# A change to a kernel

A Trainium2 kernel in raw Bass. Each change is traced through the code before it is run; then its result is given, and at the end why.

## The inputs

From the reference program:

~~~python
kernel_name = 'mk_flamingo_gated_d4_seqx_r4_a23e6f'
~~~

The reference program's inputs, by name, type and shape:

~~~text
x: float32 [8, 256, 256]
ctx_1024: float32 [8, 256, 256]
mask_BxS2_bf1: bool [8, 256]
g_xattn: float32 [4]
g_ffn: float32 [4]
L0_ffn_w_gate: float32 [704, 256]
L0_ffn_w_up: float32 [704, 256]
L0_ffn_w_down: float32 [256, 704]
L1_xattn_Wq: float32 [256, 1024]
L1_xattn_Wk: float32 [256, 1024]
L1_xattn_Wv: float32 [256, 1024]
L1_xattn_Wo: float32 [1024, 256]
L1_xattn_bo: float32 [256]
L1_ffn_gate_W: float32 [8, 256]
L1_ffn_w1_e: float32 [8, 256, 1024]
L1_ffn_w3_e: float32 [8, 256, 1024]
L1_ffn_w2_e: float32 [8, 1024, 256]
L1_ffn_w1_s: float32 [8, 256, 128]
L1_ffn_w3_s: float32 [8, 256, 128]
L1_ffn_w2_s: float32 [8, 128, 256]
L2_xattn_W_out: float32 [256, 256]
L2_xattn_b_out: float32 [256]
L2_ffn_w_gate: float32 [768, 256]
L2_ffn_w_up: float32 [768, 256]
L2_ffn_w_down: float32 [256, 768]
L3_ffn_w_gate: float32 [1024, 256]
L3_ffn_w_up: float32 [1024, 256]
L3_ffn_w_down: float32 [256, 1024]
~~~

## The kernel

This version passes the check below. Parts that the changes do not touch are left out, as marked.

~~~python
from contextlib import ExitStack
import concourse.bass as bass
from concourse import mybir
P = 128
F32 = mybir.dt.float32
F32R = mybir.dt.float32r
BF16 = mybir.dt.bfloat16
U32 = mybir.dt.uint32
I32 = mybir.dt.int32
U8 = mybir.dt.uint8
ALU = mybir.AluOpType
ACT = mybir.ActivationFunctionType
AX = mybir.AxisListType
B, S, D = 8, 256, 256
TILES = B * S // P
KD = D // P
# ... lines 17 to 20 left out
class Chain:
    def __init__(self, sem, per):
        self.sem, self.per = sem, per
    def turn(self, eng, n):
        self.eng, self.n, self.j = eng, n, 0
        return self
    def link(self, ins):
# ... lines 28 to 30 left out
        self.eng.wait_ge(self.sem, self.n * self.per + self.j)
# ... lines 32 to 34 left out
    def sb(self, name, shape, dt=F32):
        return self.ctx.enter_context(self.nc.sbuf_tensor(name, shape, dt))
    def sem(self, name):
        return self.ctx.enter_context(self.nc.semaphore(name))
# ... lines 39 to 57 left out
    def sb(self, name, shape, dt=F32):
        return self.ctx.enter_context(self.nc.sbuf_tensor(f"{self.name}_{name}", shape, dt))
    def ps(self, name, shape, dt=F32):
        return self.ctx.enter_context(self.nc.psum_tensor(f"{self.name}_{name}", shape, dt))
    def sem(self, name):
        self.sems.append(self.nc.alloc_semaphore(f"{self.name}_{name}"))
        return self.sems[-1]
def pipeline(eng, n, front, back):
    front(0, 0)
    front(1, 1)
    back(0, 0)
    front(2, 0)
    back(1, 1)
    with eng.Fori(0, (n - 4) // 2) as i:
        front(2 * i + 3, 1)
        back(2 * i + 2, 0)
        front(2 * i + 4, 0)
        back(2 * i + 3, 1)
    front(n - 1, 1)
    back(n - 2, 0)
    back(n - 1, 1)
def schedule(eng, n, steps):
    most = max(lag for lag, _ in steps)
    def turn(u, par):
        for lag, step in steps:
            if not isinstance(u, int) or 0 <= u - lag < n:
                step(u - lag, (par - lag) % 2)
    first = most + 2 + most % 2
    for u in range(first):
        turn(u, u % 2)
    with eng.Fori(0, (n - first) // 2) as i:
        turn(2 * i + first, 0)
# ... lines 90 to 95 stand in the diff
        self.stats = st.sb("ln_stats", [P, 2, 6])
        self.mv = st.sb("ln_mean_var", [P, 2, 2])
        self.rstd = st.sb("ln_rstd", [P, 2])
        self.stats_ready = st.sem("ln_stats_ready")
# ... lines 100 to 102 left out
        self.done = st.sem("ln_done")
    def vector_stats(self, dve, t, par, x_done=None):
# ... lines 105 to 118 left out
    def gpsimd_all(self, pool):
        with pool.Fori(0, TILES // 2) as i:
            self.gpsimd_rstd(pool, 2 * i, 0)
            self.gpsimd_rstd(pool, 2 * i + 1, 1)
    def vector_apply(self, dve, t, par):
        dve.wait_ge(self.rstd_ready, t + 1)
        self.nc.vector.tensor_scalar(self.core.xn[:, t, :], self.core.x[:, t, :], self.mv[:, par, 0:1],
                                     self.rstd[:, par:par + 1], ALU.subtract, ALU.mult).then_inc(self.done, 1)
# ... lines 127 to 129 left out
def later(t):
    return not isinstance(t, int) or t >= 2
def transpose_weights(nc, pe, act, parts, ps, ident, ready, filled, copied):
    for g, (blocks, out) in enumerate(parts):
# ... lines 134 to 140 left out
        else:
            act.wait_ge(filled, g + 1)
            nc.scalar.activation(out, ps[:, g % 2, 0:len(blocks) * P], ACT.Copy).then_inc(copied, 1)
# ... lines 144 to 146 left out
        self.ps = [st.ps(f"{name}{k}", [P, 512]) for k in range(n)]
        self.filled = [st.sem(f"{name}{k}_filled") for k in range(n)]
        self.empty = [st.sem(f"{name}{k}_empty") for k in range(n)]
class Walk:
    def __init__(self, banks, eng):
        self.banks, self.eng = banks, eng
# ... lines 153 to 161 left out
    def fill(self):
        k, n = use = self.use()
        if not isinstance(n, int) or n > 1:
            self.eng.wait_ge(self.banks.empty[k], n - 1)
        return self.banks.ps[k], self.banks.filled[k], use
    def drain(self):
        use = self.use()
        self.when_filled(use)
        return self.banks.ps[use[0]], self.banks.empty[use[0]]
    def when_filled(self, use):
        self.eng.wait_ge(self.banks.filled[use[0]], use[1])
    def when_read(self, use):
        self.eng.wait_ge(self.banks.empty[use[0]], use[1])
    def when_all_read(self):
        for k in range(self.banks.n):
            self.eng.wait_ge(self.banks.empty[k], self.base[k] + self.count[k])
    def loop(self, i, per):
        each = [len(range(k, per, self.banks.n)) for k in range(self.banks.n)]
        before = [b + c for b, c in zip(self.base, self.count)]
# ... lines 181 to 185 left out
def stage_load(nc, core, ins):
    with ExitStack() as ctx:
        st = Stage(nc, ctx, "load")
# ... lines 189 to 208 left out
        def _(pool):
            nc.gpsimd.memset(core.minus_half[:, :], -0.5).then_inc(const_a, 1)
            nc.gpsimd.memset(core.eps[:, :], LN_EPS)
            nc.gpsimd.memset(core.ident[:, :], 0.0).then_inc(const_a, 1)
# ... lines 213 to 226 left out
def load_batches(sp, core, ins, xs, xs_in, xs_free, cs, cs_in, cs_free):
    ctx_tiles = ins["ctx_1024"].rearrange("b (h p) d -> p b h d", p=P)
# ... lines 229 to 240 left out
def stage_fast_attention(nc, core, ins):
    TEMP = 32.0
    tg = core.tg[:, 0:1]
    with ExitStack() as ctx:
        st = Stage(nc, ctx, "fa")
        norm = Norm(core, st)
        xs = st.sb("q", [P, 2, 2, D])
        cs = st.sb("kv", [P, 2, 2, D])
# ... lines 249 to 252 left out
        total, rtot = st.sb("total", [P, 2, KD]), st.sb("rtot", [P, 2, KD])
        ps_t = st.ps("ps_t", [P, 2, KD, S])
        ps_s = st.ps("ps_s", [P, 2, KD, D])
        ps_o = st.ps("ps_o", [P, 2, 2, D])
        xs_in = [st.sem(f"xs_in{j}") for j in range(2)]
        cs_in = [st.sem(f"cs_in{j}") for j in range(2)]
# ... lines 259 to 270 left out
        def _(pe):
# ... lines 272 to 288 left out
            def back(b, par):
                pe.wait_ge(attn_ready, KD * (b + 1))
                pe.wait_ge(vt_ready, b + 1)
                if reused(b):
                    pe.wait_ge(x_done, 2 * (b - 1))
                for h in range(2):
                    for ct in range(KD):
                        last = nc.tensor.matmul(ps_o[:, par, h, :], vT[:, par, ct, h * P:(h + 1) * P],
                                                attn_n[:, par, ct, :], start=(ct == 0), stop=(ct == KD - 1))
                last.then_inc(out_ps, 1)
# ... lines 299 to 323 left out
        def _(dve):
# ... lines 325 to 341 left out
            def back(b, par):
                dve.wait_ge(out_ps, b + 1)
                for h in range(2):
                    residual(nc, dve, core, tg, ps_o[:, par, h, :], 2 * b + h, x_done)
                for h in range(2):
                    norm.vector_stats(dve, 2 * b + h, h, x_done)
# ... lines 348 to 354 left out
    def __init__(self, nc, st, name, width, bufs=2):
        self.nc, self.width = nc, width
        nb = width // self.BLOCK
        self.amax, self.scale = st.sb(f"{name}_amax", [P, bufs, nb]), st.sb(f"{name}_scale", [P, bufs, nb])
# ... lines 359 to 387 left out
    def gpsimd(self, pool, n, par, dst, dst_free=None):
# ... lines 389 to 400 left out
def stage_fp4_ffn(nc, core, ins):
    tg = core.tg[:, 4:5]
    FF = ins["L0_ffn_w_gate"].shape[0]
    FT = -(-FF // P)
    FP = FT * P
    HALF = FF // 2
    with ExitStack() as outer:
# ... lines 408 to 416 left out
            ps = st.ps("ps", [P, 2, 4 * P])
# ... lines 418 to 465 left out
        with ExitStack() as ctx:
# ... lines 467 to 470 left out
            xT = st.sb("xT", [P, 2, KD, P])
# ... lines 472 to 474 left out
            ps_x = st.ps("ps_x", [P, 512])
            ps_g = st.ps("ps_g", [P, 2, 512])
# ... lines 477 to 488 left out
                def turn_x(t, par):
                    pe.wait_ge(quant.ready, t + 1)
                    if not isinstance(t, int) or t >= 1:
                        pe.wait_ge(xT_ready, t)
                    for kt in range(KD):
                        last = nc.tensor.transpose(ps_x[:, kt * P:(kt + 1) * P], xq[:, par, kt * P:(kt + 1) * P],
                                                   core.ident[:, :])
                    last.then_inc(x_ps, 1)
# ... lines 497 to 529 left out
            def _(act):
                nc.scalar.preload_act_table(ACT.Silu)
                def copy_x(t, par):
                    act.wait_ge(x_ps, t + 1)
                    if later(t):
                        act.wait_ge(gu_ps, 2 * (t - 1))
                    nc.scalar.activation(xT[:, par, :, :].rearrange("p k n -> p (k n)"), ps_x[:, 0:D], ACT.Copy
                                         ).then_inc(xT_ready, 1)
# ... lines 538 to 552 left out
            def _(dve):
                def front(t, par):
                    for c in range(2):
                        dve.wait_ge(silu_done, 2 * t + c + 1)
                        nc.vector.tensor_tensor(h[:, c, :], sg[:, c, :], ps_u[:, c, 0:HALF], ALU.mult
                                                ).then_inc(h_ready, 1)
                        dve.wait_ge(h_ready, 2 * t + c + 1)
                        quanth.vector(dve, 2 * t + c, c, h[:, c, :])
                def back(t, par):
                    dve.wait_ge(out_ps, t + 1)
                    residual(nc, dve, core, tg, ps_o[:, 0:D], t, x_done)
                    norm.vector_stats(dve, t, par, x_done)
# ... lines 565 to 570 left out
            def _(pool):
# ... lines 572 to 574 left out
                def front(t, par):
                    for c in range(2):
                        quanth.gpsimd(pool, 2 * t + c, c, hq[:, par, c * HALF:(c + 1) * HALF],
                                      (h_ps, 2 * (t - 1)) if later(t) else None)
                def back(t, par):
                    norm.gpsimd_rstd(pool, t, par)
                schedule(pool, TILES, ((5, back), (2, front), (0, ahead)))
def stage_cross_attention(nc, core, ins):
# ... lines 583 to 590 left out
    with ExitStack() as ctx:
        st = Stage(nc, ctx, "ca")
# ... lines 593 to 598 left out
        xs, cs = st.sb("xs", [P, 2, D]), st.sb("cs", [P, 2, D])
        xT, cT = st.sb("xT", [P, KD, S]), st.sb("cT", [P, KD, S])
# ... lines 601 to 609 left out
        main, turned = Banks(st, "main", 4), Banks(st, "turned", 2)
        ps_av = [st.ps(f"av{k}", [P, 512]) for k in range(2)]
        w_in = [st.sem(f"w_in{j}") for j in range(4)]
        small_in, const, mask_ready, bias_ready = st.sem("small_in"), st.sem("const"), st.sem("mask_ready"), st.sem("bias_ready")
        bias_added = st.sem("bias_added")
        xs_in, cs_in = st.sem("xs_in"), st.sem("cs_in")
# ... lines 616 to 638 left out
            ctx_tiles = ins["ctx_1024"].rearrange("b (h p) d -> p b h d", p=P)
# ... lines 640 to 751 left out
        def _(act):
# ... lines 753 to 757 left out
            act.wait_ge(const, 1)
            def project(b):
# ... lines 760 to 771 left out
                for h in range(2):
                    for c in range(2):
                        ps, empty = wm.drain()
                        nc.scalar.activation(v[:, h, c * 512:(c + 1) * 512], ps[:, :], ACT.Copy).then_inc(empty, 1)
# ... lines 776 to 857 left out
        def _(pool):
            nc.gpsimd.memset(qT[:, :, :, :], 0.0).then_inc(const, 1)
            pool.wait_ge(bias_ready, 1)
            with pool.Fori(0, TILES) as t:
                nc.gpsimd.tensor_tensor(core.x[:, t, :], core.x[:, t, :], bias[:, :], ALU.add).then_inc(bias_added, 1)
            norm.gpsimd_all(pool)
def stage_moe(nc, core, ins):
    E = ins["L1_ffn_gate_W"].shape[0]
    F = ins["L1_ffn_w1_e"].shape[2]
    TOP = 2
    NS = ins["L1_ffn_w1_s"].shape[0]
# ... lines 869 to 875 stand in the diff
        keep = Stage(nc, outer, "moe")
        slot = keep.sb("slot", [P, TILES, TOP], U32)
        gate = keep.sb("gate", [P, TILES, TOP])
        shared_gate = keep.sb("shared_gate", [P, 1])
        table = keep.sb("table", [1, E + 2], I32)
        with ExitStack() as ctx:
# ... lines 882 to 884 left out
            xs, xT = st.sb("xs", [P, 2, 2, D]), st.sb("xT", [P, 2, KD, S])
# ... lines 886 to 888 left out
            ex, total, rtotal = st.sb("ex", [P, TILES, E]), st.sb("total", [P, TILES]), st.sb("rtotal", [P, TILES])
# ... lines 890 to 894 left out
            both = st.sb("both", [P, TILES, E], BF16)
            before = st.sb("before", [P, P], BF16)
# ... lines 897 to 899 left out
            tiles = st.sb("tiles", [P, 4, E])
            starts = st.sb("starts", [P, 5, E + 1])
            place = st.sb("place", [P, 3, TILES, E])
            picked, slot_f = st.sb("picked", [P, TOP, TILES, E]), st.sb("slot_f", [P, TILES, TOP])
            table_f = st.sb("table_f", [1, E + 2])
# ... lines 905 to 911 stand in the diff
            both_ready, counts_ps, slots_ready = st.sem("both_ready"), st.sem("counts_ps"), st.sem("slots_ready")
            cleared, plain_in = st.sem("cleared"), st.sem("plain_in")
            steps = Chain(st.sem("steps"), 200)
            block = ctx.enter_context(nc.Block())
            @block.sync
            def _(sp):
                sp.dma_start(gw[:, :], ins["L1_ffn_gate_W"]).then_inc(gw_in, 16)
                def load(t, par):
                    if later(t):
                        sp.wait_ge(x_ps, t - 1)
                    sp.dma_start(xs[:, par, :, :], core.xn[:, bass.ds(2 * t, 2), :]).then_inc(xs_in[par], 16)
                load(0, 0)
                load(1, 1)
                with sp.Fori(0, B // 2 - 1) as i:
                    load(2 * i + 2, 0)
                    load(2 * i + 3, 1)
                sp.dma_start(x_list[0:TILES * P, :].rearrange("(t p) d -> p t d", p=P), core.xn[:, :, :]
                             ).then_inc(plain_in, 16)
                sp.wait_ge(const, 1)
# ... lines 931 to 938 left out
            def _(pe):
                pe.wait_ge(gw_in, 16)
                for kt in range(KD):
                    last = nc.tensor.transpose(ps_g[:, kt * E:(kt + 1) * E], gw[:, kt * P:(kt + 1) * P],
                                               core.ident[0:E, 0:E])
                last.then_inc(gw_ps, 1)
                def front(t, par):
                    pe.wait_ge(xs_in[par], 16 * (t // 2 + 1))
                    if later(t):
                        pe.wait_ge(xT_ready, t - 1)
                    for kt in range(KD):
                        for m in range(2):
                            last = nc.tensor.transpose(ps_x[par][:, kt * S + m * P:kt * S + (m + 1) * P],
                                                       xs[:, par, m, kt * P:(kt + 1) * P], core.ident[:, :])
                    last.then_inc(x_ps, 1)
                def back(t, par):
                    pe.wait_ge(xT_ready, t + 1)
                    for m in range(2):
                        for kt in range(KD):
                            last = nc.tensor.matmul(ps_l[:, bass.ds((2 * t + m) * E, E)],
                                                    xT[:, par, kt, m * P:(m + 1) * P], gwT[:, kt, :],
                                                    start=(kt == 0), stop=(kt == KD - 1))
                    last.then_inc(logits_ps, 1)
# ... lines 962 to 964 left out
                pe.wait_ge(const, 5)
                flat = both[:, :, :].rearrange("p t e -> p (t e)")
                nc.tensor.matmul(ps_r[:, 0:TILES * E], before[:, :], flat, start=True, stop=True)
                nc.tensor.matmul(ps_t[:, 0:TILES * E], ones[:, :], flat, start=True, stop=True).then_inc(counts_ps, 1)
            @block.scalar
            def _(act):
# ... lines 971 to 974 left out
                def copy(t, par):
# ... lines 976 to 978 left out
                    nc.scalar.activation(xT[:, par, :, :].rearrange("p k n -> p (k n)"), ps_x[par][:, :], ACT.Copy
                                         ).then_inc(xT_ready, 1)
# ... lines 981 to 988 left out
            def _(pool):
                nc.gpsimd.memset(zeros[:, :], 0.0).then_inc(const, 1)
                nc.gpsimd.memset(ones[:, :], 1.0).then_inc(const, 1)
                nc.gpsimd.memset(before[:, :], 0.0).then_inc(const, 1)
                nc.gpsimd.iota(iota_i[:, :], pattern=[[1, E]], base=0, channel_multiplier=0).then_inc(const, 1)
                pool.wait_ge(const, 4)
                nc.gpsimd.affine_select(out=before[:, :], in_=before[:, :], compare_op=ALU.is_ge, fill=1.0,
                                        base=0, pattern=[[-1, P]], channel_multiplier=1).then_inc(const, 1)
            @block.vector
            def _(dve):
                link = steps.turn(dve, 0).link
                dve.wait_ge(const, 4)
# ... lines 1001 to 1061 left out
def moe_experts(nc, core, ins, x_list, y_list, table, slot):
    E = ins["L1_ffn_gate_W"].shape[0]
    F = ins["L1_ffn_w1_e"].shape[2]
    SEGMENTS, FT = E + 1, F // P
    FH = FT // 2
    with ExitStack() as ctx:
        st = Stage(nc, ctx, "me")
# ... lines 1069 to 1071 left out
        xT = st.sb("xT", [P, KD, P])
# ... lines 1073 to 1075 left out
        ps_g, ps_u = ([st.ps(f"ps_{n}{c}", [P, 512]) for c in range(2)] for n in "gu")
        ps_x, ps_y = st.ps("ps_x", [P, 512]), st.ps("ps_y", [P, 512])
        w_in = [st.sem(f"w_in{j}") for j in range(2)]
        x_in, x_ps, xT_ready = st.sem("x_in"), st.sem("x_ps"), st.sem("xT_ready")
# ... lines 1080 to 1088 left out
        def _(sp):
# ... lines 1090 to 1098 left out
            def load_x(t):
                sp.dma_start(x_tile[:, :], x_tiles[:, t, :]).then_inc(x_in, 16)
# ... lines 1101 to 1132 left out
        def _(pe):
            def turn_x(t):
                pe.wait_ge(x_in, 16 * (t + 1))
                for kt in range(KD):
                    last = nc.tensor.transpose(ps_x[:, kt * P:(kt + 1) * P], x_tile[:, kt * P:(kt + 1) * P],
                                               core.ident[:, :])
                last.then_inc(x_ps, 1)
# ... lines 1140 to 1177 left out
        def _(act):
            nc.scalar.preload_act_table(ACT.Silu)
            def copy_x(t):
                act.wait_ge(x_ps, t + 1)
                nc.scalar.activation(xT[:, :, :].rearrange("p k n -> p (k n)"), ps_x[:, 0:D], ACT.Copy
                                     ).then_inc(xT_ready, 1)
# ... lines 1184 to 1229 left out
        st = Stage(nc, ctx, "mc")
# ... lines 1231 to 1272 left out
def stage_local_attention(nc, core, ins):
# ... lines 1274 to 1281 left out
    with ExitStack() as ctx:
        st = Stage(nc, ctx, "la")
# ... lines 1284 to 1289 left out
        xs = st.sb("xs", [P, 2, 4, D])
        xT = st.sb("xT", [P, 2, KD, S])
# ... lines 1292 to 1300 left out
        scores, turned, av, misc = Banks(st, "scores", 4), Banks(st, "turned", 2), Banks(st, "av", 1), Banks(st, "misc", 1)
        small_in, const, const2 = st.sem("small_in"), st.sem("const"), st.sem("const2")
        bias_ready, bias_added = st.sem("bias_ready"), st.sem("bias_added")
        xs_in, vw_in = [[st.sem(f"{n}{j}") for j in range(2)] for n in ("xs_in", "vw_in")]
# ... lines 1305 to 1368 left out
        def _(pe):
# ... lines 1370 to 1404 left out
            def turn(b, par, nb):
                n = UNITS * b + nb
                uses.clear()
                for k in range(2):
                    pe.wait_ge(e_ready, 2 * n + k + 1)
                    ps, filled, use = wt.fill()
                    uses.append(use)
                    for j in range(4):
                        last = nc.tensor.transpose(ps[:, j * P:(j + 1) * P], e[:, nb % 2, k, j * P:(j + 1) * P],
                                                   core.ident[:, :])
                    last.then_inc(filled, 1)
            def back(b, par, nb):
# ... lines 1417 to 1444 left out
        def _(act):
# ... lines 1446 to 1461 left out
            def front(b, par, nb):
                n = UNITS * b + nb
                ws.skip(2)
                for k in range(2):
                    act.wait_ge(s_ready, 2 * n + k + 1)
                    nc.scalar.activation(e[:, nb % 2, k, :], e[:, nb % 2, k, :], ACT.Exp).then_inc(e_ready, 1)
            def turn(b, par, nb):
                n = UNITS * b + nb
                wa.skip(1)
                for k in range(2):
                    ps, empty = wt.drain()
                    if k == 0 and not (first_uses(b) and n < 2):
                        act.wait_ge(av.filled[0], n - 1)
                    nc.scalar.activation(eT[:, nb % 2, k, :], ps[:, :], ACT.Copy).then_inc(empty, 1)
            def final(b, par):
                ps, empty = wm.drain()
                nc.scalar.activation(aoT[:, :, :].rearrange("p k s -> p (k s)"), ps[:, :], ACT.Copy).then_inc(empty, 1)
# ... lines 1479 to 1481 left out
        def _(dve):
# ... lines 1483 to 1505 left out
            def back(b, par, nb):
# ... lines 1507 to 1533 left out
        def _(pool):
            nc.gpsimd.memset(kT[:, :, :, 0:W], 0.0).then_inc(const, 1)
            nc.gpsimd.memset(vw[:, :, :, :, 2 * DH:VC], 1.0).then_inc(const, 1)
            nc.gpsimd.memset(vw[0:W, :, 0, :, 0:2 * DH], 0.0).then_inc(const, 1)
            nc.gpsimd.memset(own[:, :], 1.0).then_inc(const, 1)
            nc.gpsimd.memset(masks[:, :, :, :], 0.0).then_inc(const, 1)
            pool.wait_ge(const, 5)
            nc.gpsimd.affine_select(out=own[:, :], in_=own[:, :], compare_op=ALU.is_ge, fill=0.0, base=0,
                                    pattern=[[-DH, 8]], channel_multiplier=1).then_inc(const, 1)
            pool.wait_ge(const, 6)
            nc.gpsimd.affine_select(out=own[:, :], in_=own[:, :], compare_op=ALU.is_ge, fill=0.0, base=DH - 1,
                                    pattern=[[DH, 8]], channel_multiplier=-1).then_inc(const, 1)
            for h in range(2):
                pool.wait_ge(const, 7 + h)
                half = masks[h * W:(h + 1) * W, :, :, :]
                nc.gpsimd.affine_select(out=half, in_=half, compare_op=ALU.is_ge, fill=NEG, base=W,
                                        pattern=[[0, 2], [0, 4], [-1, P]], channel_multiplier=1).then_inc(const, 1)
            pool.wait_ge(const, 9)
            nc.gpsimd.memset(masks[:, 0, :, 0:W], NEG).then_inc(const2, 1)
            nc.gpsimd.tensor_copy(ident16[:, :], core.ident[:, :]).then_inc(const2, 1)
# ... lines 1554 to 1559 left out
            def spread(b, par, nb):
# ... lines 1561 to 1565 left out
                for kt in range(KD):
                    last = nc.gpsimd.tensor_tensor(
                        qd[:, nb % 2, kt, :, :].rearrange("p j (h q) -> p (j h) q", h=2),
                        xT[:, par, kt, W * nb:W * (nb + 1)].unsqueeze(1).broadcast_to([P, 8, W]),
# ... lines 1570 to 1577 left out
                for h in range(2):
                    norm.gpsimd_rstd(pool, 2 * b + h, h)
            pool.wait_ge(bias_ready, 1)
            with pool.Fori(0, TILES) as t:
# ... lines 1582 to 1597 stand in the diff
        keep = Stage(nc, outer, "if")
        wT = keep.sb("wT", [P, 2, KD, FF])
        wdT = keep.sb("wdT", [P, FT, D])
        scal = keep.sb("scal", [P, 24])
        magic = keep.sb("magic", [P, 1])
        gate, up = keep.sb("gate", [P, TILES, FF]), keep.sb("up", [P, TILES, FF])
        with ExitStack() as ctx:
# ... lines 1605 to 1607 left out
            N = FT * D
# ... lines 1609 to 1611 left out
            ps = st.ps("ps", [P, 2, 512])
# ... lines 1613 to 1618 left out
            for w in range(2):
                for kt in range(KD):
                    for r0 in range(0, FT, 3):
# ... lines 1622 to 1624 left out
            for kt in range(FT):
                parts.append(([wq[2][:, r * FF + kt * P:r * FF + (kt + 1) * P] for r in range(2)], wdT[:, kt, :]))
# ... lines 1627 to 1671 left out
def int_gate_up(nc, core, wT, scal, gate, up):
    FF = gate.shape[2]
    HALF = FF // 2
    with ExitStack() as ctx:
        st = Stage(nc, ctx, "ig")
        xr, xi = st.sb("xr", [P, 2, D]), st.sb("xi", [P, 2, D])
        xT = st.sb("xT", [P, 2, KD, P])
        tile_max, all_max, most = st.sb("tile_max", [P, 2, 4]), st.sb("all_max", [P, 4]), st.sb("most", [P, 2])
        reach = st.sb("reach", [P, 2])
        ps_x = st.ps("ps_x", [P, 512])
        ps = [st.ps(f"ps{j}", [P, 512]) for j in range(4)]
        cleared, scaled, x_ready, x_ps, xT_ready = (st.sem(n) for n in ("cleared", "scaled", "x_ready", "x_ps",
# ... lines 1684 to 1688 left out
        def _(pe):
            def turn_x(t, par):
                pe.wait_ge(x_ready, t + 1)
                if not isinstance(t, int) or t >= 1:
                    pe.wait_ge(xT_ready, t)
                for kt in range(KD):
                    last = nc.tensor.transpose(ps_x[:, kt * P:(kt + 1) * P], xi[:, par, kt * P:(kt + 1) * P],
                                               core.ident[:, :])
                last.then_inc(x_ps, 1)
            def gate_up(t, par):
                pe.wait_ge(xT_ready, t + 1)
# ... lines 1700 to 1711 left out
        def _(act):
            def copy_x(t, par):
                act.wait_ge(x_ps, t + 1)
                if later(t):
                    act.wait_ge(mm, 4 * (t - 1))
                nc.scalar.activation(xT[:, par, :, :].rearrange("p k n -> p (k n)"), ps_x[:, 0:D], ACT.Copy
                                     ).then_inc(xT_ready, 1)
# ... lines 1719 to 1759 left out
def int_gating(nc, core, scal, magic, gate, up):
    FF = gate.shape[2]
    SIG = 65536.0
    for phase in range(2):
        with ExitStack() as ctx:
# ... lines 1765 to 1796 left out
            def _(dve):
# ... lines 1798 to 1834 left out
                if phase == 0:
                    link(nc.vector.tensor_scalar(scal[:, 10:11], scal[:, 2:3], 1.0 / SIG, None, ALU.mult))
                    unit, scale, to_int = scal[:, 10:11], scal[:, 8:9], scal[:, 9:10]
                else:
                    link(nc.vector.tensor_scalar(scal[:, 11:12], scal[:, 8:9], scal[:, 3:4], None, ALU.mult))
                    unit, scale, to_int = scal[:, 11:12], scal[:, 12:13], scal[:, 13:14]
# ... lines 1841 to 1847 left out
            def _(pool):
                def body(t, par):
                    if phase == 0:
                        pool.wait_ge(si_ready, t + 1)
                        other = d[:, par, :]
                    else:
                        pool.wait_ge(gi_ready, t + 1)
                        other = up[:, t, :]
                    nc.gpsimd.tensor_tensor(gate[:, t, :], gi[:, par, :], other, ALU.mult).then_inc(product, 1)
# ... lines 1857 to 1860 left out
def int_down(nc, core, tg, wdT, scal, magic, gate):
    FF = gate.shape[2]
    FT = FF // P
    with ExitStack() as ctx:
        st = Stage(nc, ctx, "id")
# ... lines 1866 to 1874 left out
        def _(act):
            def front(t, par):
                if later(t):
                    act.wait_ge(h_ready, t - 1)
                nc.scalar.activation(a[:, par, :], gate[:, t, :], ACT.Identity, scale=scal[:, 13:14],
                                     bias=magic[:, :]).then_inc(a_ready, 1)
            def back(t, par):
                for c in range(2):
                    act.wait_ge(h_ps, 2 * t + c + 1)
                    if later(t):
                        act.wait_ge(out_ps, t - 1)
                    nc.scalar.activation(hT[:, par, 3 * c:3 * c + 3, :].rearrange("p k n -> p (k n)"),
                                         ps_h[c][:, 0:3 * P], ACT.Copy).then_inc(hT_ready, 1)
            schedule(act, TILES, ((0, front), (2, back)))
        @block.tensor
        def _(pe):
            def front(t, par):
                pe.wait_ge(h_ready, t + 1)
                if not isinstance(t, int) or t >= 1:
                    pe.wait_ge(hT_ready, 2 * t)
                for c in range(2):
                    for j in range(3):
                        f = 3 * c + j
                        last = nc.tensor.transpose(ps_h[c][:, j * P:(j + 1) * P], h[:, par, f * P:(f + 1) * P],
                                                   core.ident[:, :])
                    last.then_inc(h_ps, 1)
            def back(t, par):
                if later(t):
                    pe.wait_ge(x_done, t - 1)
                for c in range(2):
                    pe.wait_ge(hT_ready, 2 * t + c + 1)
                    for j in range(3):
                        f = 3 * c + j
                        last = nc.tensor.matmul(ps_o[par][:, 0:D], hT[:, par, f, :], wdT[:, f, :],
                                                start=(f == 0), stop=(f == FT - 1))
                last.then_inc(out_ps, 1)
            schedule(pe, TILES, ((2, front), (3, back)))
        @block.vector
        def _(dve):
            def front(t, par):
                dve.wait_ge(a_ready, t + 1)
                if later(t):
                    dve.wait_ge(h_ps, 2 * (t - 1))
                nc.vector.tensor_scalar(h[:, par, :], a[:, par, :], MAGIC, QMAX, ALU.subtract, ALU.min
                                        ).then_inc(h_ready, 1)
            def back(t, par):
                dve.wait_ge(out_ps, t + 1)
                residual(nc, dve, core, scal[:, 16:17], ps_o[par][:, 0:D], t, x_done)
                norm.vector_stats(dve, t, par, x_done)
            schedule(dve, TILES, ((1, front), (3, back), (4, lambda t, par: norm.vector_apply(dve, t, par))))
# ... lines 1925 to 1927 left out
def stage_scan(nc, core, ins):
    TB = 16
    NBLK = S // TB
    LR = 1.0 / D
# ... lines 1932 to 1936 left out
    with ExitStack() as outer:
# ... lines 1938 to 1941 left out
        scan_products(nc, core, ins, gd, gdiag, p0, gp, LR, TB)
        scan_steps(nc, core, gdiag, p0, gp, y_all, LR, TB)
        scan_output(nc, core, y_all)
def scan_products(nc, core, ins, gd, gdiag, p0, gp, LR, TB):
    NBLK = S // TB
    with ExitStack() as ctx:
# ... lines 1948 to 1964 stand in the diff
                rows = gd[b, :].rearrange("(k r) -> k r", k=NBLK)[:, 0:TB * S].rearrange("k (s t) -> k s t", t=S)
                sp.dma_start(gdiag[:, b, :, :], rows[:, :, 0:TB]).then_inc(diag_out, 16)
# ... lines 1967 to 2033 stand in the diff
    C = KD * B
    with ExitStack() as ctx:
        st = Stage(nc, ctx, "ss")
        g = st.sb("g", [P, 2, B, TB, TB])
# ... lines 2038 to 2042 left out
        part = st.sb("part", [P, 2, C])
# ... lines 2044 to 2060 left out
        def blocks(eng, body):
            body(0, 0)
            body(1, 1)
            with eng.Fori(0, NBLK // 2 - 2) as i:
# ... lines 2065 to 2074 left out
        def _(sp):
            def body(k, par):
                if later(k):
                    sp.wait_ge(v_ready, TB * (k - 1))
                sp.dma_start(g[:, par, :, :, :].rearrange("p b s t -> p (b s t)"),
                             gdiag.rearrange("k b s t -> k (b s t)")[bass.ds(k, 1), :].rearrange("o n -> (o n)")
                             .partition_broadcast(P)).then_inc(g_in[par], 16)
            blocks(sp, body)
        @block.scalar
        def _(act):
            nc.scalar.preload_act_table(ACT.Sigmoid)
            def body(k, par):
                if later(k):
                    act.wait_ge(y_stored, k - 1)
                for j in range(TB):
                    act.wait_ge(v_ready, TB * k + j + 1)
                    nc.scalar.activation(y[:, par, :, j], v[:, :, j], ACT.Sigmoid).then_inc(y_ready, 1)
            blocks(act, body)
        @block.vector
        def _(dve):
# ... lines 2095 to 2101 left out
            def first_v(k, par):
                for lo, hi, done in ((0, 2, v_ready), (2, TB, v_all)):
                    if isinstance(k, int) and k == 0:
                        ins = nc.vector.tensor_copy(by_batch(v[:, :, :])[:, :, :, lo:hi], p0[:, :, :, lo:hi])
                    else:
                        ins = nc.vector.tensor_tensor(
# ... lines 2108 to 2110 left out
                    ins.then_inc(done, 1)
# ... lines 2112 to 2145 left out
            def body(k, par):
# ... lines 2147 to 2170 left out
        def _(pool):
# ... lines 2172 to 2186 left out
            def body(k, par):
# ... lines 2188 to 2212 left out
        def _(pe):
            for n in range(1, NBLK):
                par = n % 2
                def products(s, h):
# ... lines 2217 to 2230 left out
                for h in range(KD):
                    nc.tensor.transpose(ps_z[h][:, 0:P], z[:, h * B:(h + 1) * B, :].rearrange("p b t -> p (b t)"),
                                        core.ident[:, :]).then_inc(z_ps, 1)
# ... lines 2234 to 2237 left out
def scan_output(nc, core, y_all):
    tg = core.tg[:, 3:4]
    with ExitStack() as ctx:
        st = Stage(nc, ctx, "so")
        norm = Norm(core, st)
        ps = [st.ps(f"ps{j}", [P, 512]) for j in range(4)]
# ... lines 2244 to 2246 left out
        def _(pe):
            for t in range(TILES):
# ... lines 2249 to 2251 left out
                for h in range(KD):
                    last = nc.tensor.transpose(ps[t % 4][:, h * P:(h + 1) * P],
                                               y_all[:, h, b, half * P:(half + 1) * P], core.ident[:, :])
                last.then_inc(y_ps, 1)
        @block.vector
        def _(dve):
            def front(t, j):
                dve.wait_ge(y_ps, t + 1)
                residual(nc, dve, core, tg, ps[j][:, 0:D], t, x_done)
                norm.vector_stats(dve, t, j % 2, x_done)
            def back(t, j):
                norm.vector_apply(dve, t, j % 2)
            front(0, 0)
            with dve.Fori(0, TILES // 4 - 1) as i:
                for j in range(4):
                    front(4 * i + j + 1, (j + 1) % 4)
                    back(4 * i + j, j)
            for t in range(TILES - 4, TILES):
                if t + 1 < TILES:
                    front(t + 1, (t + 1) % 4)
                back(t, t % 4)
        @block.gpsimd
        def _(pool):
            norm.gpsimd_all(pool)
# ... lines 2276 to 2282 stand in the diff
        keep = Stage(nc, outer, "bf")
        wT = keep.sb("wT", [P, 2, KD, FF], BF16)
        wdT = keep.sb("wdT", [P, FT, D], BF16)
        ident16 = keep.sb("ident16", [P, P], BF16)
        magic = keep.sb("magic", [P, 2])
        wscale = keep.sb("wscale", [P, 3])
        xmax, xr, xs = (keep.sb(n, [P, TILES]) for n in ("xmax", "xr", "xs"))
        c_up = keep.sb("c_up", [P, TILES])
        c_out = keep.sb("c_out", [P, 1])
        with ExitStack() as ctx:
# ... lines 2293 to 2299 stand in the diff
            steps = Chain(st.sem("steps"), 40)
            ones_ready, summed, reduced, clipped, tern_ready, filled, copied = (st.sem(n) for n in (
                "ones_ready", "summed", "reduced", "clipped", "tern_ready", "filled", "copied"))
            block = ctx.enter_context(nc.Block())
            parts, ready = [], []
            for w in range(2):
                for kt in range(KD):
                    for r0 in range(0, FT, 4):
# ... lines 2308 to 2310 left out
            for kt in range(FT):
                parts.append(([tern[2][:, r * FF + kt * P:r * FF + (kt + 1) * P] for r in range(2)], wdT[:, kt, :]))
# ... lines 2313 to 2320 left out
            def _(dve):
                link = steps.turn(dve, 0).link
                nc.vector.memset(magic[:, 0:1], MAGIC).then_inc(ones_ready, 1)
                nc.vector.memset(magic[:, 1:2], -MAGIC).then_inc(ones_ready, 1)
                nc.vector.tensor_copy(ident16[:, :], core.ident[:, :]).then_inc(ones_ready, 1)
                link(nc.vector.tensor_reduce(xmax[:, :], core.xn[:, :, :], AX.X, ALU.max, apply_absolute_value=True))
# ... lines 2327 to 2329 left out
                link(nc.vector.tensor_scalar(xs[:, :], xmax[:, :], 1.0 / AMAX, None, ALU.mult))
# ... lines 2331 to 2362 left out
def bit_tiles(nc, core, wT, wdT, ident16, magic, xr, xs, wscale, c_up, c_out):
    FF = wT.shape[3]
    FT = FF // P
    HALF = FF // 2
    AMAX = 127.0
    with ExitStack() as ctx:
        st = Stage(nc, ctx, "bt")
        xa, xi = st.sb("xa", [P, 2, D]), st.sb("xi", [P, 2, D], BF16)
        xT = st.sb("xT", [P, 2, KD, P], BF16)
# ... lines 2372 to 2376 left out
        ps_x = st.ps("ps_x", [P, 1024], BF16)
        ps_g = [st.ps(f"ps_g{c}", [P, 512]) for c in range(2)]
# ... lines 2379 to 2381 left out
        xa_ready, xi_ready, x_ps, xT_ready = (st.sem(n) for n in ("xa_ready", "xi_ready", "x_ps", "xT_ready"))
# ... lines 2383 to 2390 left out
        def _(act):
            nc.scalar.preload_act_table(ACT.Silu)
            def copy_x(t, par):
                act.wait_ge(x_ps, t + 1)
                if later(t):
                    act.wait_ge(up_ps, 2 * (t - 1))
                nc.scalar.activation(xT[:, par, :, :].rearrange("p k n -> p (k n)"), ps_x[:, 0:D], ACT.Copy
                                     ).then_inc(xT_ready, 1)
            def gate_silu(t, par):
                act.wait_ge(cg_ready, t + 1)
                for c in range(2):
# ... lines 2402 to 2404 left out
                    nc.scalar.activation(sg[:, par, c * HALF:(c + 1) * HALF], ps_g[c][:, :], ACT.Silu,
                                         scale=cg[:, par:par + 1]).then_inc(sg_ready, 1)
# ... lines 2407 to 2420 left out
        def _(pool):
            def body(t, par):
                if later(t):
                    pool.wait_ge(xi_ready, t - 1)
                nc.gpsimd.tensor_tensor(xa[:, par, :], core.xn[:, t, :],
                                        xr[:, bass.ds(t, 1)].broadcast_to([P, D]), ALU.mult).then_inc(xa_ready, 1)
                if later(t):
                    pool.wait_ge(sg_ready, 2 * (t - 1))
                nc.gpsimd.tensor_tensor(cg[:, par:par + 1], xs[:, bass.ds(t, 1)], wscale[:, 0:1], ALU.mult
                                        ).then_inc(cg_ready, 1)
# ... lines 2431 to 2471 left out
        def _(pe):
            def turn_x(t, par):
                pe.wait_ge(xi_ready, t + 1)
                if not isinstance(t, int) or t >= 1:
                    pe.wait_ge(xT_ready, t)
                for kt in range(KD):
                    last = nc.tensor.transpose(ps_x[:, kt * P:(kt + 1) * P], xi[:, par, kt * P:(kt + 1) * P],
                                               ident16[:, :])
                last.then_inc(x_ps, 1)
# ... lines 2481 to 2508 left out
def build(nc, ins, out, stages=99):
    with ExitStack() as ctx:
        core = Core(nc, ctx)
        core.x = core.sb("x_res", [P, TILES, D])
        core.xn = core.sb("x_norm", [P, TILES, D])
        core.ident = core.sb("ident", [P, P])
        core.minus_half = core.sb("minus_half", [P, 1])
        core.eps = core.sb("eps", [P, 1])
        core.carrier = core.sb("carrier", [P, CARRIERS])
        core.tg = core.sb("tanh_g", [P, 8])
# ... lines 2519 to 2523 left out
        st = Stage(nc, ctx, "store")
# ... lines 2525 to 2551 left out
~~~

## The check

Each version is built for the chip and then run in the instruction-level simulator with its race detector on. The run must end, and the outputs must be finite and agree with the reference within bounds. A version can fail by a data race, a semaphore race, a deadlock, NaN or inf, wrong values, a read of memory that it has not written, or a refusal by the build. The simulator fills memory that was never written with NaN and refuses most reads of bytes that still belong to an earlier tile.

## Change 1, to the kernel above

~~~diff
--- before.py
+++ after.py
@@ -90,6 +90,12 @@
         turn(2 * i + first + 1, 1)
     for u in range(n, n + most):
         turn(u, u % 2)
+def round_loop(eng, tiles, body):
+    body(0, 0)
+    body(1, 1)
+    with eng.Fori(0, tiles // 2 - 1) as i:
+        body(2 * i + 2, 0)
+        body(2 * i + 3, 1)
 class Norm:
     def __init__(self, core, st):
         self.core, self.nc = core, core.nc
@@ -869,7 +875,6 @@
     ALPHA = 0.5
     MAX_TILES = TILES + TOP * TILES + E
     ROWS = (MAX_TILES + 1) * P
-    FT = F // P
     x_list = nc.dram_tensor("moe_x_list", [ROWS, D], F32, kind="Internal").ap()
     y_list = nc.dram_tensor("moe_y_list", [ROWS, D], F32, kind="Internal").ap()
     with ExitStack() as outer:
@@ -905,7 +910,7 @@
             ps_x = [st.ps(f"ps_x{j}", [P, 512]) for j in range(2)]
             ps_l, ps_r, ps_t, ps_g = (st.ps(n, [P, 512]) for n in ("ps_l", "ps_r", "ps_t", "ps_g"))
             gw_in, xs_in = st.sem("gw_in"), [st.sem(f"xs_in{j}") for j in range(2)]
-            const, const_v = st.sem("const"), st.sem("const_v")
+            const = st.sem("const")
             gw_ps, gw_ready, x_ps, xT_ready, logits_ps = (st.sem(n) for n in ("gw_ps", "gw_ready", "x_ps", "xT_ready",
                                                                                "logits_ps"))
             shifted_ready, exp_done = st.sem("shifted_ready"), st.sem("exp_done")
@@ -1582,16 +1587,9 @@
                 nc.gpsimd.tensor_tensor(core.x[:, t, :], core.x[:, t, :], bias[:, :], ALU.add).then_inc(bias_added, 1)
             batches(pool, [(wm, 4)], prep, nothing, spread, nothing, final, finish)
 QMAX = 32767.0
-def round_loop(eng, tiles, body):
-    body(0, 0)
-    body(1, 1)
-    with eng.Fori(0, tiles // 2 - 1) as i:
-        body(2 * i + 2, 0)
-        body(2 * i + 3, 1)
 def stage_int_ffn(nc, core, ins):
     FF = ins["L2_ffn_w_gate"].shape[0]
     FT = FF // P
-    HALF = FF // 2
     BLOCK, WMAX = 32, 7.0
     tg = core.tg[:, 6:7]
     with ExitStack() as outer:
@@ -1948,17 +1946,29 @@
         st = Stage(nc, ctx, "sp")
         xs, cs = st.sb("xs", [P, 2, 2, D]), st.sb("cs", [P, 2, 2, D])
         xT, cT = st.sb("xT", [P, 2, KD, S]), st.sb("cT", [P, 2, KD, D])
+        xT_all = st.sb("xT_all", [P, B, KD, S])
         gs = st.sb("gs", [P, 2, 2, S])
-        ps_x, ps_c, ps_p, ps_g = (st.ps(n, [P, 2, 2, S]) for n in ("ps_x", "ps_c", "ps_p", "ps_g"))
+        ps_t, ps_m = (st.ps(n, [P, 2, 2, S]) for n in ("ps_t", "ps_m"))
+        ps_c, ps_p = (st.ps(n, [P, 2, 2, S]) for n in ("ps_c", "ps_p"))
         xs_in, cs_in, g_out = [[st.sem(f"{n}{j}") for j in range(2)] for n in ("xs_in", "cs_in", "g_out")]
-        turned, xT_ready, cT_ready, products, p0_ready, gs_ready = (st.sem(n) for n in (
-            "turned", "xT_ready", "cT_ready", "products", "p0_ready", "gs_ready"))
+        x_turned, c_turned, xT_ready, xT_kept, cT_ready, g_ps, p_ps, p0_ready, gs_ready = (st.sem(n) for n in (
+            "x_turned", "c_turned", "xT_ready", "xT_kept", "cT_ready", "g_ps", "p_ps", "p0_ready", "gs_ready"))
         diag_out, gp_in = st.sem("diag_out"), st.sem("gp_in")
         block = ctx.enter_context(nc.Block())
         @block.sync
         def _(sp):
-            load_batches(sp, core, ins, xs, xs_in, lambda e, n: e.wait_ge(turned, n),
-                         cs, cs_in, lambda e, n: e.wait_ge(turned, n))
+            def load_x(b, par):
+                if later(b):
+                    sp.wait_ge(x_turned, b - 1)
+                sp.dma_start(xs[:, par, :, :], core.xn[:, bass.ds(2 * b, 2), :]).then_inc(xs_in[par], 16)
+            def load_c(b, par):
+                if later(b):
+                    sp.wait_ge(c_turned, b - 1)
+                sp.dma_start(cs[:, par, :, :], ins["ctx_1024"].rearrange("b (h p) d -> p b h d", p=P)[:, b, :, :]
+                             ).then_inc(cs_in[par], 16)
+            round_loop(sp, B, load_x)
+            load_c(0, 0)
+            load_c(1, 1)
             for par in range(2):
                 sp.wait_ge(g_out[par], 16 * B // 2)
             for b in range(B):
@@ -1967,67 +1977,84 @@
             for b in range(B):
                 sp.dma_start(gp[b * TB:(b + 1) * TB, :, :],
                              gd[b, 0:S * S].rearrange("(k s t) -> s k t", s=TB, t=S)).then_inc(gp_in, 16)
+            with sp.Fori(0, B // 2 - 1) as i:
+                load_c(2 * i + 2, 0)
+                load_c(2 * i + 3, 1)
             sp.wait_ge(diag_out, 16 * B)
             sp.wait_ge(gp_in, 16 * B)
         @block.tensor
         def _(pe):
-            def front(b, par):
+            def turn(src, ps, par, done):
+                for kt in range(KD):
+                    for h in range(2):
+                        last = nc.tensor.transpose(ps[:, par, kt, h * P:(h + 1) * P],
+                                                   src[:, par, h, kt * P:(kt + 1) * P], core.ident[:, :])
+                last.then_inc(done, 1)
+            def multiply(lhs, rhs, ps, par, done):
+                for h in range(2):
+                    for kt in range(KD):
+                        last = nc.tensor.matmul(ps[:, par, h, :], lhs[:, par, kt, h * P:(h + 1) * P], rhs(kt),
+                                                start=(kt == 0), stop=(kt == KD - 1))
+                last.then_inc(done, 1)
+            def turn_x(b, par):
                 pe.wait_ge(xs_in[par], 16 * (b // 2 + 1))
+                if later(b):
+                    pe.wait_ge(xT_ready, b - 1)
+                    pe.wait_ge(xT_kept, b - 1)
+                turn(xs, ps_t, par, x_turned)
+            def gram(b, par):
+                pe.wait_ge(xT_ready, b + 1)
+                if later(b):
+                    pe.wait_ge(gs_ready, b - 1)
+                multiply(xT, lambda kt: xT[:, par, kt, :], ps_m, par, g_ps)
+            def turn_c(b, par):
                 pe.wait_ge(cs_in[par], 16 * (b // 2 + 1))
                 if later(b):
-                    pe.wait_ge(xT_ready, b - 1)
                     pe.wait_ge(cT_ready, b - 1)
-                for src, ps in ((xs, ps_x), (cs, ps_c)):
-                    for kt in range(KD):
-                        for h in range(2):
-                            last = nc.tensor.transpose(ps[:, par, kt, h * P:(h + 1) * P],
-                                                       src[:, par, h, kt * P:(kt + 1) * P], core.ident[:, :])
-                last.then_inc(turned, 1)
-            def back(b, par):
-                pe.wait_ge(xT_ready, b + 1)
+                turn(cs, ps_c, par, c_turned)
+            def start(b, par):
                 pe.wait_ge(cT_ready, b + 1)
+                if isinstance(b, int) and b == 0:
+                    pe.wait_ge(xT_kept, B)
                 if later(b):
                     pe.wait_ge(p0_ready, b - 1)
-                    pe.wait_ge(gs_ready, b - 1)
-                for lhs, ps in ((cT, ps_p), (xT, ps_g)):
-                    for h in range(2):
-                        for kt in range(KD):
-                            last = nc.tensor.matmul(ps[:, par, h, :], lhs[:, par, kt, h * P:(h + 1) * P],
-                                                    xT[:, par, kt, :], start=(kt == 0), stop=(kt == KD - 1))
-                last.then_inc(products, 1)
-            pipeline(pe, B, front, back)
+                multiply(cT, lambda kt: xT_all[:, b, kt, :], ps_p, par, p_ps)
+            pipeline(pe, B, turn_x, gram)
+            pipeline(pe, B, turn_c, start)
         @block.scalar
         def _(act):
-            def front(b, par):
-                act.wait_ge(turned, b + 1)
+            def copy_x(b, par):
+                act.wait_ge(x_turned, b + 1)
                 if later(b):
-                    act.wait_ge(products, b - 1)
-                nc.scalar.activation(xT[:, par, :, :], ps_x[:, par, :, :], ACT.Copy).then_inc(xT_ready, 1)
-            def back(b, par):
-                act.wait_ge(products, b + 1)
+                    act.wait_ge(g_ps, b - 1)
+                nc.scalar.activation(xT[:, par, :, :], ps_t[:, par, :, :], ACT.Copy).then_inc(xT_ready, 1)
+            def keep_g(b, par):
+                act.wait_ge(g_ps, b + 1)
                 if later(b):
                     act.wait_ge(g_out[par], 16 * (b // 2))
-                nc.scalar.activation(gs[:, par, :, :], ps_g[:, par, :, :], ACT.Copy, scale=LR).then_inc(gs_ready, 1)
-            def store(b, par):
+                nc.scalar.activation(gs[:, par, :, :], ps_m[:, par, :, :], ACT.Copy, scale=LR).then_inc(gs_ready, 1)
                 act.wait_ge(gs_ready, b + 1)
                 act.dma_start(gd[bass.ds(b, 1), 0:S * S].rearrange("o (h p t) -> p (o h) t", p=P, t=S),
                               gs[:, par, :, :]).then_inc(g_out[par], 16)
-            def back_and_store(b, par):
-                back(b, par)
-                store(b, par)
-            pipeline(act, B, front, back_and_store)
+            def copy_c(b, par):
+                act.wait_ge(c_turned, b + 1)
+                if later(b):
+                    act.wait_ge(p_ps, b - 1)
+                nc.scalar.activation(cT[:, par, :, :], ps_c[:, par, :, :], ACT.Copy).then_inc(cT_ready, 1)
+            pipeline(act, B, copy_x, keep_g)
+            round_loop(act, B, copy_c)
         @block.vector
         def _(dve):
-            def front(b, par):
-                dve.wait_ge(turned, b + 1)
-                if later(b):
-                    dve.wait_ge(products, b - 1)
-                nc.vector.tensor_copy(cT[:, par, :, :], ps_c[:, par, :, :]).then_inc(cT_ready, 1)
-            def back(b, par):
-                dve.wait_ge(products, b + 1)
+            def keep_x(b, par):
+                dve.wait_ge(x_turned, b + 1)
+                nc.vector.tensor_scalar(xT_all[:, bass.ds(b, 1), :, :].rearrange("p o k s -> p (o k) s"),
+                                        ps_t[:, par, :, :], 1.0, None, ALU.mult).then_inc(xT_kept, 1)
+            def keep_p(b, par):
+                dve.wait_ge(p_ps, b + 1)
                 nc.vector.tensor_scalar(p0[:, :, bass.ds(b, 1), :].rearrange("p h o t -> p (h o) t"),
                                         ps_p[:, par, :, :], 1.0, None, ALU.mult).then_inc(p0_ready, 1)
-            pipeline(dve, B, front, back)
+            round_loop(dve, B, keep_x)
+            round_loop(dve, B, keep_p)
 def scan_steps(nc, core, gdiag, p0, gp, y_all, LR, TB):
     NBLK = S // TB
     EARLY = TB - 4
@@ -2276,7 +2303,6 @@
 def stage_bit_ffn(nc, core, ins):
     FF = ins["L3_ffn_w_gate"].shape[0]
     FT = FF // P
-    HALF = FF // 2
     N = FF * KD
     AMAX = 127.0
     with ExitStack() as outer:
@@ -2293,7 +2319,7 @@
             st = Stage(nc, ctx, "bw")
             nat = [st.sb(f"nat{w}", [P, N]) for w in range(3)]
             tern = [st.sb(f"tern{w}", [P, N], BF16) for w in range(3)]
-            part, total, mean = (st.sb(n, [P, 3]) for n in ("part", "total", "mean"))
+            part, total = st.sb("part", [P, 3]), st.sb("total", [P, 3])
             inv = st.sb("inv", [P, 3])
             ps = st.ps("ps", [P, 2, 2 * 512], BF16)
             w_in = [st.sem(f"w_in{w}") for w in range(3)]
~~~

### Trace

1. Hunks in order.
 - `round_loop` moves above `Norm`, body unchanged.
 - `stage_moe` loses `FT` and `const_v`.
 - `stage_int_ffn` and `stage_bit_ffn` lose `HALF`, and `mean` goes from the weight stage.
 - `scan_products` gains `xT_all` [P, 8, 2, 256]. PSUM becomes `ps_t`, `ps_m`, `ps_c`, `ps_p`. `turned` and `products` split into `x_turned`, `c_turned`, `g_ps`, `p_ps`, with a new `xT_kept`.
 - SP loads x first, two c tiles, the DRAM rounds, then the remaining c tiles. PE runs two pipelines.
 - ACT takes the `cT` copy as well as `xT` and `gs`. DVE copies `ps_t` into `xT_all`, then `ps_p` into `p0`.

2. Are the removed names still used? `moe_experts`, `int_gate_up` and `bit_tiles` each define their own `FT` or `HALF` in printed lines. `const_v` and `mean` appear in no other printed line. Uses inside left-out lines cannot be seen. `round_loop` is now defined earlier at module level, so its callers still find it.

3. Does PSUM fit? Each tensor [P, 2, 2, 256] fp32 is 4096 B per partition, or two banks, and each `par` is 2048 B, one bank. Four tensors take eight banks, the same count as before. The new SBUF tensor takes 8·2·256·4 = 16 KiB per partition. The full SBUF total cannot be formed, but the printed stage buffers `xs, cs, xT, cT, gs` are only 4 KiB each, so this small growth gives no reason for a refusal.

4. Can the x half deadlock? PE order for B = 8 is turn_x 0, turn_x 1, gram 0, turn_x 2, gram 1, then the loop of two trips (3, gram 2, 4, gram 3; 5, gram 4, 6, gram 5), then 7, gram 6, gram 7. ACT order is copy 0, copy 1, keep_g 0, copy 2, keep_g 1, and so on.
 - turn_x(2) waits `xT_ready` ≥ 1 and `xT_kept` ≥ 1; copy 0 and keep_x 0 have no other need than `x_turned` ≥ 1.
 - copy 2 waits `g_ps` ≥ 1, from gram 0, issued before turn_x 2.
 - gram 2 waits `xT_ready` ≥ 3 and `gs_ready` ≥ 1, from copy 2 and keep_g 0. Both stand ahead of anything that needs gram 2.
 - At the end, gram 7 waits `xT_ready` ≥ 8 and `gs_ready` ≥ 6. ACT has reached copy 7 and keep_g 5 by then. No cycle.

5. Can the c half deadlock? SP issues load_c(0) and load_c(1) without a wait, then waits each `g_out[par]` ≥ 64. Those come from ACT's eight stores, four per parity, which depend only on the x half. PE's turn_c(2) needs `cs_in[0]` ≥ 32, issued after the `gp` DMAs, and that load waits only `c_turned` ≥ 1, from turn_c(0). ACT reaches copy_c after its first pipeline, and copy_c(2) waits `p_ps` ≥ 1 from start(0). start(0) waits `xT_kept` ≥ 8, from a DVE loop that needs only `x_turned`. The last trip, start(7), waits `cT_ready` ≥ 8 and `p0_ready` ≥ 6, both supplied. It ends.

6. Are the semaphore counts unambiguous? load_x(b) waits `x_turned` ≥ b − 1, so the tile b − 2 load on the same `xs_in[par]` was already waited for by PE. `cs_in` goes the same way through `c_turned`. On `g_out[par]`, keep_g(b) waits 16·(b // 2) before the next store on that parity is issued: 16 at b = 2, 48 at b = 7. One DMA is in flight per semaphore. Each compute semaphore has one incrementing engine; `cT_ready` is now ACT's alone. No fault here.

7. Are the buffers reused safely? `xT[par]` is rewritten after `g_ps` ≥ b − 1, when gram b − 2 has read it; `xT_all` is not involved. `ps_t[par]` is rewritten after both readers of tile b − 2 finished. `gs` waits its store, `cT[par]` waits `p_ps`, `ps_p[par]` waits `p0_ready`, `ps_m[par]` waits `gs_ready`. SP's DRAM reads follow both full `g_out` counts.

8. Does `start` read written data with the right shape? keep_x writes `xT_all[:, bass.ds(b, 1), :, :]` viewed [P, 2, 256] from `ps_t[:, par]`, the same layout that ACT puts in `xT`. The rhs `xT_all[:, b, kt, :]` is [P, 256], with lhs [P, 128], fp32, output 256 columns. `pe.wait_ge(xT_kept, B)` before the first product covers every tile, including loop trips where `b` is a register value. The two accumulation groups in one bank run one after the other, so a later `start` clears only bits of a finished group. Values are the same products as before.

9. Who reads each PSUM bank, and when? Formerly `ps_x` and `ps_g` were read by ACT, and `ps_c` and `ps_p` by DVE, one reader each. Now `ps_m` and `ps_c` have only ACT and `ps_p` only DVE, but `ps_t[:, par, :, :]` has two. ACT: `act.wait_ge(x_ps...)` has the counterpart here `act.wait_ge(x_turned, b + 1)` followed by the `xT` activation. DVE: `dve.wait_ge(x_turned, b + 1)` followed by the `xT_all` tensor_scalar. (The first quoted name belongs to another stage; only the `x_turned` wait applies.)

10. Does anything order these two reads? At b = 0, PE raises `x_turned` to 1. ACT's first instruction is copy 0, with no `later` wait, and DVE's first is keep_x 0, with no other wait. Both read bank `ps_t[:, 0]`, 512 fp32 columns on all 128 partitions, from the same increment. ACT does not wait on `xT_kept`; DVE does not wait on `xT_ready`. Only PE waits on both, afterwards. The same holds for b = 1 and later tiles, unless ACT happens to lag.

11. Is read against read harmless? By bytes it would be, since neither writes. The Trainium skill's PSUM page says otherwise for a bank: two different engines in one bank × quadrant at once raise `PSUM_COLLISION`, ScalarE read with VectorE read included, and readers mostly get wrong data. The hardware does not arbitrate. Two whole-bank reads released by one semaphore overlap at the first tile. The remaining doubt is whether the checker counts a pair of reads as a bank conflict.

12. Weighing. Loops, counts, buffer reuse, shapes and values all close. The one open place is the unordered pair on `ps_t`, met at tile 0 before any later effect. The forecast is a PSUM bank conflict between copy_x and keep_x, reported as a race. If pairs of reads are not flagged, the version should pass, the riskiest new access being `xT_all[:, b, kt, :]`, closed by `pe.wait_ge(xT_kept, B)`.

Verdict before the run: it fails with a data race (chance of passing: 40 in 100).

### Result

The version failed with a data race.

~~~text
PsumBankConflict: PSUM bank conflict (core 0): Activation READ(sp_ps_t) and the earlier DVE READ(sp_ps_t) both use PSUM bank 0, partitions 0-31, and nothing orders them: the earlier instruction is DVE instruction #2410 and engine Activation is only synchronized with DVE instructions through #2409.
Prior Instruction I-10341 : DVE TensorScalarPtr wait:S[sp_x_turned]>=1 out=[dt.float32@sp_xT_all_set:[[4096, 128], [1, 512]]] in=[dt.float32@sp_ps_t_set:[[1024, 128], [1, 512]], 1] op0=AluOpType.mult reverse0=False op1=AluOpType.bypass reverse1=False apply_transpose=False is_tensor_scalar_addr=False is_scalar_tensor_tensor=False is_tensor_tensor_scan=False negate_second_output=False  update:S[sp_xT_kept]++1
Current Instruction I-10235 : ACT Activation wait:S[sp_x_turned]>=1 out=[dt.float32@sp_xT_set:[[1024, 128], [1, 512]]] in=[dt.float32@sp_ps_t_set:[[1024, 128], [1, 512]], 0, 1, 0] func=ActivationFunctionType.Copy  update:S[sp_xT_ready]++1
~~~

## Trying a fix

Step 10 found it: DVE #2410, `keep_x`, and the Activation read in `copy_x` share bank 0 (`ps_t`), both released by `sp_x_turned` ≥ 1. Activation knows DVE only through #2409. One repair is to order the pair; making `keep_x` wait for `xT_ready` does so.

~~~diff
--- before.py
+++ after.py
@@ -2047,5 +2047,5 @@
         def _(dve):
             def keep_x(b, par):
-                dve.wait_ge(x_turned, b + 1)
+                dve.wait_ge(xT_ready, b + 1)
                 nc.vector.tensor_scalar(xT_all[:, bass.ds(b, 1), :, :].rearrange("p o k s -> p (o k) s"),
                                         ps_t[:, par, :, :], 1.0, None, ALU.mult).then_inc(xT_kept, 1)
~~~

`xT_ready` ≥ b + 1 puts DVE behind copy b and, through it, behind the transposes. Copy b + 2 on that bank follows `turn_x`, which already waits `xT_kept` ≥ b + 1, so the reverse pair is ordered too. No cycle appears: `copy_x`, `gram` and `keep_g` have no wait on `xT_kept` of their own, and `turn_x` for tile b, which stands ahead of them, needs it only through tile b − 2. The other PSUM tensors have one reader each. The remaining risk is a fault hidden in the c half or a later stage. Chance of passing: 91 in 100.

The patched version passed the check.

The run confirms that the conflict is gone and that no second fault stops the check; the patched version was not run on a chip. It cures the fault: every byte is still copied from `ps_t`, but DVE's read of a tile now follows ACT's. Given up is the overlap of those two reads; DVE may still read one bank while ACT reads the other.

## Why change 1 failed

The rule is in the Trainium skill's PSUM page: two different engines may not use one bank and quadrant at once, reads against reads included, so the accesses need an order between them. The kernel before the change was protected by giving each bank one reader: ACT took `ps_x` and `ps_g`, DVE took `ps_c` and `ps_p`.

A chip would be harmed too if the reads overlap (not run): the page measured the error and wrong data for ScalarE and VectorE reads of one bank.

The trace in hindsight. The forecast was right. Step 10 decided it, and step 11 brought the rule for two reads. The result settles the doubt left there: this checker does flag a pair of reads. Step 9 quotes `act.wait_ge(x_ps...)`, which belongs to another stage, and corrects that itself in the same step. The bank sizes, the pipeline order, the semaphore counts and the 16 KiB of `xT_all` recount as written. In step 6, "One DMA is in flight per semaphore" holds for `xs_in`, `cs_in` and `g_out` but not for `diag_out` and `gp_in`: SP issues eight DMAs on each with no wait between them, which is safe because each is waited for only at its full count, `16 * B`. In step 10, "unless ACT happens to lag" is wrong as an exception: a lag makes no order, so the pair stands unordered at every tile. Step 2 on the removed names rested partly on left-out lines, as it says. The trace named no second fault, and the patched version met none.

To carry over. When a change lets a second engine use a PSUM bank and quadrant, even only to read, check that a wait or a chain of waits orders the two accesses, since a common wait on the producer leaves them unordered.
